# A change to a kernel

A Trainium2 kernel in Tile for eight cores. Each change is traced through the code before it is run; then its result is given, and at the end why.

## The inputs

From the reference program:

~~~python
kernel_name = 'mk_seq_postln_d1_jaxref_r8_bc137d'
~~~

The reference program's inputs, by name, type and shape, before any split over the cores:

~~~text
L0_attn_x: bfloat16 [4, 1024, 128]
L0_attn_W_in: bfloat16 [384, 128]
L0_attn_W_out: bfloat16 [128, 192]
L0_attn_conv_w: bfloat16 [192, 1, 3]
L0_attn_conv_b: bfloat16 [192]
L0_attn_dt_w: bfloat16 [192, 192]
L0_attn_dt_b: bfloat16 [192]
L0_attn_A: bfloat16 [192]
L0_attn_Dp: bfloat16 [192]
L0_ffn_gate_w: bfloat16 [8, 128]
L0_ffn_w1: bfloat16 [8, 128, 128]
L0_ffn_b1: bfloat16 [8, 128]
L0_ffn_w2: bfloat16 [8, 128, 128]
L0_ffn_b2: bfloat16 [8, 128]
L0_ffn_w3: bfloat16 [8, 128, 128]
L0_ffn_b3: bfloat16 [8, 128]
L0_ffn_sw1: bfloat16 [128, 128]
L0_ffn_sb1: bfloat16 [128]
L0_ffn_sw2: bfloat16 [128, 128]
L0_ffn_sb2: bfloat16 [128]
L0_ffn_sw3: bfloat16 [128, 128]
L0_ffn_sb3: bfloat16 [128]
~~~

## The kernel

This version passes the check below.

~~~python
import concourse.tile as tile
from concourse import mybir, bass
from concourse.libnrt import PhysicalAddress, get_fabric, logical_to_physical_core_id
BF = mybir.dt.bfloat16
F32 = mybir.dt.float32
ET = mybir.EngineType
OP = mybir.AluOpType
AF = mybir.ActivationFunctionType
AX = mybir.AxisListType
NARM = 128
def input_shard_spec():
    return {}
def _pa(arm, r):
    base = arm.logical - arm.logical % 8
    return PhysicalAddress.from_phys(
        logical_to_physical_core_id(base + r, arm.node_id_4), node_id=arm.node_id_4
    )
def _mask(a, b):
    return get_fabric().get_dma_mask(a.rid, int(a.se_id), b.rid, int(b.se_id))
def _first(m, n):
    return sum(1 << i for i in [i for i in range(16) if m >> i & 1][:n])
def kernel(tc, ins, outs):
    nc = tc.nc
    out = outs[0]
    I = {k.replace("L0_attn_", "").replace("L0_ffn_", ""): v for k, v in ins.items()}
    xf = I["x"][:, :, :].rearrange("b l d -> (b l) d")
    of = out[:, :, :].rearrange("b l d -> (b l) d")
    act = nc.scalar.activation
    mm = nc.tensor.matmul
    V = nc.vector
    G = nc.gpsimd
    with tc.tile_pool(name="sb", bufs=1) as sb, tc.tile_pool(name="wk", bufs=4) as wk, \
            tc.psum_pool(name="ps", bufs=1) as ps, \
            tc.manual_schedule(engines={ET.PE, ET.Activation, ET.DVE, ET.Pool, ET.SP}):
        nth = [0]
        def psum(tag, dt=F32, cols=512):
            if tag == "h3":
                nth[0] += 1
                tag = "h3" + "abc"[nth[0] % 3]
            return ps.tile([128, cols], dt, name="ps_" + tag, tag=tag, bufs=2 if tag in ("h1", "y") else 1)
        def T(shape, name, dt=BF):
            return sb.tile(shape, dt, name=name)
        xin = T([128, 2, 2, 128], "xin")
        xh = T([2, 128], "xh")
        allo = T([128, 8, 4, 128], "allo")
        car = T([128, 3], "car", F32)
        carr = T([128, 3], "carr", F32)
        cars = T([128, 2], "cars", F32)
        fold = T([128, 128], "fold", F32)
        shift = T([128, 128], "shift", F32)
        win = T([96, 4, 128], "win")
        cwb = T([128, 192, 3], "cwb")
        dtw = T([96, 2, 192], "dtw")
        wo = T([128, 192], "wo")
        vr = T([4, 192], "vr")
        vf = T([128, 2, 4], "vf", F32)
        bcol = T([128, 2, 9], "bcol")
        ge = T([8, 128], "ge")
        gec = T([8, 128], "gec")
        gw = T([128, 8], "gw")
        b2 = T([128, 128], "b2")
        w1 = T([128, 9, 128], "w1")
        w3 = T([128, 9, 128], "w3")
        w2r = T([128, 9, 128], "w2r")
        w2 = T([128, 9, 128], "w2")
        w2m = T([128, 9], "w2m", F32)
        b2r = T([128, 128], "b2r")
        b2m = T([128, 1], "b2m", F32)
        ident = T([128, 128], "ident")
        cen = T([128, 128], "cen")
        zz = T([128, 512], "zz")
        ct = T([128, 512], "ct")
        eps = T([128, 1], "eps", F32)
        def dummies(n, dep=None):
            p = psum("cb")
            for _ in range(n):
                mm(p[:], lhsT=zz[:, 0:128] if dep is None else dep, rhs=zz[:], start=True, stop=True)
        V.memset(xh[:], 0.0)
        G.dma_start(out=cwb[:], in_=I["conv_w"][:, :, :].rearrange("(a e) o k -> a (e o) k", a=1).to_broadcast([128, 192, 3]))
        for arm in tc.SwitchCoreId([ET.SP], n=NARM):
            r = arm.logical % 8
            nc.sync.dma_start(out=xin[:], in_=xf[r * 512:(r + 1) * 512, :].rearrange("(h p s) d -> p h s d", h=2, s=2))
            row = (r + 1) * 512 if r % 2 == 0 else r * 512 - 1
            dst = 1 if r % 2 == 0 else 0
            nc.sync.dma_start(out=xh[dst:dst + 1, :], in_=xf[row:row + 1, :])
        winr = I["W_in"][:, :].rearrange("(j p) d -> p j d", p=96)
        nc.scalar.preload_act_table(AF.Silu)
        nc.scalar.dma_start(out=win[:, 2:4, :], in_=winr[:, 2:4, :])
        nc.scalar.dma_start(out=win[:, 0:2, :], in_=winr[:, 0:2, :])
        V.memset(zz[:], 0.0)
        V.memset(ident[:], 1.0)
        dummies(4)
        G.affine_select(out=ident[:], in_=ident[:], compare_op=OP.is_equal, fill=0.0, base=0,
                        pattern=[[-1, 128]], channel_multiplier=1)
        for i, nm in enumerate(["conv_b", "dt_b", "A", "Dp"]):
            G.dma_start(out=vr[i:i + 1, :], in_=I[nm][:].rearrange("(o c) -> o c", o=1))
        conv_b, dt_b, Aw, Dp = (vf[:, :, i] for i in range(4))
        nc.sync.dma_start(out=dtw[:], in_=I["dt_w"][:, :].rearrange("(j p) c -> p j c", p=96))
        nc.sync.dma_start(out=wo[:], in_=I["W_out"][:, :])
        nc.sync.dma_start(out=ge[:], in_=I["gate_w"][:, :])
        V.memset(carr[:], 0.0)
        V.memset(eps[:], 1e-5)
        V.memset(b2r[:], 0.0)
        V.memset(ct[:], 1.0)
        wT = T([128, 4, 192], "wT")
        xT = T([128, 514], "xT")
        px = [psum(tag, BF, 1024) for tag in ("h3", "y")]
        for t in range(4):
            nc.tensor.transpose(px[t // 2][:, t % 2 * 128:(t % 2 + 1) * 128], xin[:, t // 2, t % 2, :], ident[:])
        pz = psum("h1", BF, 1024)
        for i in range(2, 4):
            nc.tensor.transpose(pz[:, (i - 2) * 96:(i - 1) * 96], win[:, i, :], ident[:96, :96])
        dummies(1)
        pw = psum("h3", BF, 1024)
        for i in range(2):
            nc.tensor.transpose(pw[:, i * 96:(i + 1) * 96], win[:, i, :], ident[:96, :96])
        nc.tensor.transpose(pw[:, 192:194], xh[:], ident[:2, :2])
        for h, copy in ((0, nc.scalar.copy), (1, nc.vector.tensor_copy)):
            copy(xT[:, 1 + 256 * h:257 + 256 * h].rearrange("d (p s) -> d s p", s=2),
                 px[h][:, 0:256].rearrange("d (s p) -> d s p", s=2))
        V.tensor_copy(out=wT[:, 3, :], in_=pz[:, 0:192])
        for k in (1, 0, 2):
            V.tensor_tensor(out=wT[:, k, :], in0=pw[:, 0:192], in1=cwb[:, :, k], op=OP.mult)
            if k == 1:
                for i in range(2):
                    V.tensor_copy(out=xT[:, 513 * i:513 * i + 1], in_=pw[:, 192 + i:193 + i])
        V.tensor_scalar(out=cen[:], in0=ident[:], scalar1=-1.0 / 128, scalar2=None, op0=OP.add)
        xc, sz, dt, ae, u, w, cs, q, y1, pp = (T([128, 768], nm) for nm in ("xc", "sz", "dt", "ae", "u", "w", "cs", "q", "y1", "pp"))
        dwT = T([128, 3, 192], "dwT")
        woT = T([128, 3, 136], "woT")
        woD = T([128, 3, 136], "woD")
        woC = T([128, 3, 136], "woC")
        G.memset(dwT[:, 1:3, :], 0.0)
        G.memset(woT[:, 1:3, :], 0.0)
        COL = [slice(0, 512), slice(512, 768)]
        J = [slice(0, 1), slice(1, 3)]
        LOW = [slice(0, 64), slice(64, 128)]
        def proj(p, j, ks):
            for k in ks:
                st = dict(start=(k == ks[0]), stop=(k == ks[-1]))
                lo = min(k, 2) if k < 3 else 1
                if j == 0:
                    mm(p[:], lhsT=wT[:, k, 0:128], rhs=xT[:, lo:lo + 512], **st)
                else:
                    for h in range(2):
                        mm(p[LOW[h], 0:256], lhsT=wT[:, k, 128:192], rhs=xT[:, lo + 256 * h:lo + 256 * h + 256], **st)
        for j in range(2):
            p = psum("h3")
            proj(p, j, (3,))
            act(sz[:, COL[j]], p[:, 0:512 - 256 * j], AF.Silu)
        pv = psum("cb", BF, 1024)
        nc.tensor.transpose(pv[:, 0:4], vr[:, 0:128], ident[:4, :4])
        for h in range(2):
            nc.tensor.transpose(pv[LOW[h], 4:8], vr[:, 128:192], ident[:4, :4])
        V.tensor_copy(out=vf[:], in_=pv[:, 0:8].rearrange("p (j i) -> p j i", i=4))
        for j in range(2):
            p = psum("h1")
            proj(p, j, (1, 0, 2))
            act(xc[:, COL[j]], p[:, 0:512 - 256 * j], AF.Silu, bias=conv_b[:, j:j + 1])
        pd = psum("cb", BF, 1024)
        for ej in range(2):
            nc.tensor.transpose(pd[:, ej * 96:(ej + 1) * 96], dtw[:, ej, 0:128], ident[:96, :96])
            for h in range(2):
                nc.tensor.transpose(pd[LOW[h], 192 + ej * 96:192 + (ej + 1) * 96], dtw[:, ej, 128:192], ident[:96, :96])
        def wo_times(p, rhs, n):
            mm(p[:, 0:n], lhsT=wo[:, 0:128], rhs=rhs, start=True, stop=True)
            for h in range(2):
                mm(p[LOW[h], n:2 * n], lhsT=wo[:, 128:192], rhs=rhs, start=True, stop=True)
        po = psum("y")
        wo_times(po, cen[:], 128)
        def parts(dst, src, n):
            V.tensor_copy(out=dst[:, 0], in_=src[:, 0:n])
            for h in range(2):
                V.tensor_copy(out=dst[LOW[h], 1 + h], in_=src[LOW[h], n:2 * n])
        parts(dwT, pd, 192)
        parts(woT[:, :, 0:128], po, 128)
        for i in range(2):
            G.tensor_tensor(out=fold[:, LOW[i]], in0=ident[:, 0:64], in1=ident[:, 64:128], op=OP.add)
        G.memset(shift[:, 0:64], 0.0)
        G.tensor_copy(out=shift[:, 64:128], in_=ident[:, 0:64])
        gst, gmv = T([8, 6], "gst", F32), T([8, 2], "gmv", F32)
        V.bn_stats(out=gst[:], in_=ge[:])
        V.bn_aggr(out=gmv[:], in_=gst[:])
        V.tensor_scalar(out=gec[:], in0=ge[:], scalar1=gmv[:, 0:1], scalar2=None, op0=OP.subtract)
        p = psum("h1")
        mm(p[:], lhsT=dwT[:, 0, 0:128], rhs=xc[:, 0:512], start=True, stop=False)
        for h in range(2):
            mm(p[:, 256 * h:256 * h + 256], lhsT=dwT[:, 1 + h, 0:128], rhs=xc[:, 512:768], start=False, stop=h == 1)
        act(dt[:, COL[0]], p[:], AF.Softplus, bias=dt_b[:, 0:1])
        p = psum("h1")
        for h in range(2):
            mm(p[LOW[h], 0:256], lhsT=dwT[:, 0, 128:192], rhs=xc[:, 256 * h:256 * h + 256], start=True, stop=False)
            mm(p[LOW[h], 0:256], lhsT=dwT[:, 1 + h, 128:192], rhs=xc[:, 512:768], start=False, stop=True)
        act(dt[:, COL[1]], p[:, 0:256], AF.Softplus, bias=dt_b[:, 1:2])
        nc.scalar.preload_act_table_set("natural_log_exp_and_others")
        pg = psum("y", BF, 1024)
        nc.tensor.transpose(pg[:, 0:8], gec[:], ident[:8, :8])
        V.tensor_copy(out=gw[:], in_=pg[:, 0:8])
        pg = psum("h3")
        wo_times(pg, gw[:], 8)
        parts(woT[:, :, 128:136], pg, 8)
        for t, nm in ((w2r, "w2"), (w1, "w1"), (w3, "w3")):
            nc.sync.dma_start(out=t[:, 8, :], in_=I["s" + nm][:, :])
            nc.sync.dma_start(out=t[:, 0:8, :], in_=I[nm][:, :, :].rearrange("e d f -> d e f"))
            if t is w2r:
                G.dma_start(out=b2r[0:8, :], in_=I["b2"][:, :])
                G.dma_start(out=b2r[8:9, :], in_=I["sb2"][:].rearrange("(o f) -> o f", o=1))
        for i, (a, s) in enumerate([("b1", "sb1"), ("b3", "sb3")]):
            G.dma_start(out=bcol[:, i, 0:8], in_=I[a][:, :].rearrange("e f -> f e"))
            G.dma_start(out=bcol[:, i, 8:9], in_=I[s][:].rearrange("(f o) -> f o", o=1))
        cc_cm = tc.collective(replica_groups=[list(range(8))], shared_outs=[carr[:], allo[:]], sems=5)
        cc = cc_cm.__enter__()
        rs = cc.sems[0]
        H = [slice(0, 256), slice(256, 512)]
        for j in range(2):
            G.tensor_tensor(out=pp[:, COL[j]], in0=xc[:, COL[j]], in1=sz[:, COL[j]], op=OP.mult)
            V.tensor_scalar(out=woD[:, J[j], :], in0=woT[:, J[j], :], scalar1=Dp[:, j:j + 1], scalar2=None, op0=OP.mult)
        vs = [psum(tag)[:, 0:128] for tag in ("y", "h3", "y", "h3")]
        lg = [psum("h1"), psum("h3")]
        def vo(t):
            return vs[t]
        def lgt(t):
            return lg[t // 2][:, t % 2 * 8:(t % 2 + 1) * 8]
        def out_proj(t, ch, wgt, stop=False, js=(0, 1)):
            h, o = t // 2, t % 2
            lw = [(ch[:, tok(t)], wgt[:, 0]), (ch[:, 512 + o:768:2], wgt[:, 1 + h])]
            for j in js:
                mm(vo(t), lhsT=lw[j][0], rhs=lw[j][1][:, 0:128], start=False, stop=stop and j == js[-1])
            for j in js:
                mm(lgt(t), lhsT=lw[j][0], rhs=lw[j][1][:, 128:136], start=False, stop=stop and j == js[-1] and t % 2 == 1)
        def tok(t, lo=0):
            return slice(lo + 256 * (t // 2) + t % 2, lo + 256 * (t // 2) + 256, 2)
        for t in range(4):
            mm(vo(t), lhsT=xT[:, tok(t, 1)], rhs=cen[:], start=True, stop=False)
            mm(lgt(t), lhsT=xT[:, tok(t, 1)], rhs=gw[:], start=(t % 2 == 0), stop=False)
        dummies(13)
        for t in range(4):
            out_proj(t, pp, woD)
        dummies(3)
        for j in range(2):
            act(ae[:, COL[j]], dt[:, COL[j]], AF.Exp, scale=Aw[:, j:j + 1])
            V.tensor_tensor(out=u[:, COL[j]], in0=xc[:, COL[j]], in1=dt[:, COL[j]], op=OP.mult)
        V.reduce_sum(out=w2m[:], in_=w2r[:], axis=AX.X)
        V.tensor_scalar(out=w2m[:], in0=w2m[:], scalar1=-1.0 / 128, scalar2=None, op0=OP.mult)
        def center(e):
            act(w2[:, e, :], w2r[:, e, :], AF.Identity, bias=w2m[:, e:e + 1])
        for e in range(5):
            center(e)
        H = [slice(0, 256), slice(256, 512), slice(512, 768)]
        for i in (0, 1, 2):
            V.scalar_tensor_tensor(out=w[:, H[i]], in0=u[:, H[i]], scalar=1.0, in1=ae[:, H[i]],
                                   op0=OP.mult, op1=OP.mult, accum_out=car[:, i:i + 1])
        for i in (0, 2):
            G.tensor_tensor(out=q[:, H[i]], in0=ae[:, H[i]], in1=sz[:, H[i]], op=OP.mult)
        for arm in tc.SwitchCoreId([ET.Pool], n=NARM):
            r = arm.logical % 8
            if r % 2 == 0:
                pa = _pa(arm, r ^ 1)
                cc.remote_dma(carr[:], car[:], remote_sem=rs, pid=pa.pnc, routing_id=pa.rid,
                              dma_engine_mask=_first(_mask(arm.pa, pa), 1))
        for arm in tc.SwitchCoreId([ET.Pool], n=NARM):
            if arm.logical % 2:
                cc.wait_inc(rs, 1, acquire=[carr[:]])
        G.tensor_tensor(out=cars[:, 0:1], in0=carr[:, 0:1], in1=carr[:, 1:2], op=OP.add)
        pcar = psum("cb")
        mm(pcar[:, 0:1], lhsT=shift[:], rhs=car[:, 2:3], start=True, stop=False)
        mm(pcar[:, 0:1], lhsT=fold[:], rhs=carr[:, 2:3], start=False, stop=True)
        G.tensor_tensor(out=q[:, H[1]], in0=ae[:, H[1]], in1=sz[:, H[1]], op=OP.mult)
        act(woC[:, J[0], :], woT[:, J[0], :], AF.Copy, scale=cars[:, 0:1])
        nc.scalar.copy(cars[:, 1:2], pcar[:, 0:1])
        act(woC[:, J[1], :], woT[:, J[1], :], AF.Copy, scale=cars[:, 1:2])
        for e in range(5, 9):
            G.tensor_scalar(out=w2[:, e, :], in0=w2r[:, e, :], scalar1=w2m[:, e:e + 1], scalar2=None, op0=OP.add)
        def scan(i):
            V.tensor_tensor_scan(out=cs[:, H[i]], data0=w[:, H[i]], data1=w[:, H[i]],
                                 initial=car[:, 0:1] if i == 1 else 0.0, op0=OP.add, op1=OP.bypass)
        def carried(h):
            for t in (2 * h, 2 * h + 1):
                out_proj(t, q, woC)
        class LN:
            def __init__(self, src, dst, nm, rstd=None):
                self.src, self.dst = [p[:, 0:128] for p in src], dst
                self.st = T([128, 2, 6], nm + "st", F32)
                self.mv = T([128, 2, 2], nm + "mv", F32)
                self.lv = T([128, 2], nm + "lv", F32)
                self.rstd = T([128, 2], nm + "rs", F32) if rstd is None else rstd
            def stats(self, on_act=(1,)):
                for t in range(2):
                    if t in on_act:
                        act(junk[:], self.src[t], AF.Square, scale=128 ** -0.5, accum_out=self.mv[:, t, 1:2])
                    else:
                        V.bn_stats(out=self.st[:, t, :], in_=self.src[t])
                        V.bn_aggr(out=self.mv[:, t, :], in_=self.st[:, t, :])
            def scales(self):
                act(self.lv[:], self.mv[:, :, 1], AF.Ln, bias=eps[:])
                act(self.rstd[:], self.lv[:], AF.Exp, scale=-0.5)
            def norm2(self, on_act=(1,)):
                for t in range(2):
                    if t in on_act:
                        act(self.dst[:, t, :], self.src[t], AF.Copy, scale=self.rstd[:, t:t + 1])
                    else:
                        V.tensor_scalar(out=self.dst[:, t, :], in0=self.src[t], scalar1=self.rstd[:, t:t + 1], scalar2=None,
                                        op0=OP.mult)
        junk = T([128, 128], "junk")
        x1 = T([128, 4, 128], "x1")
        rs4 = T([128, 4], "rs4", F32)
        x1T = T([128, 512], "x1T")
        L1 = [LN(vs[2 * h:2 * h + 2], x1[:, 2 * h:2 * h + 2], "a%d" % h, rs4[:, 2 * h:2 * h + 2]) for h in range(2)]
        def x1t(h):
            pt = psum("h1", BF, 1024)
            for t in range(2):
                nc.tensor.transpose(pt[:, t * 128:(t + 1) * 128], x1[:, 2 * h + t, :], ident[:])
            return pt
        yo = T([128, 4, 128], "yo")
        def send():
            for arm in tc.SwitchCoreId([ET.Pool], n=NARM):
                r = arm.logical % 8
                pa = _pa(arm, 0)
                def m(s):
                    k = _mask(_pa(arm, s), pa)
                    return k
                for h in range(2):
                    sl = slice(2 * h, 2 * h + 2)
                    if r != 0:
                        cc.remote_dma(allo[:, r, sl], yo[:, sl], remote_sem=cc.sems[1 + 2 * h + (r > 3)],
                                      pid=pa.pnc, routing_id=pa.rid, dma_engine_mask=m(r))
                    else:
                        for i, (lo, hi) in enumerate(((1, 4), (4, 8))):
                            cc.wait_inc(cc.sems[1 + 2 * h + i], sum(bin(m(s)).count("1") for s in range(lo, hi)),
                                        acquire=[allo[:, lo:hi, sl]])
        ofr = of[:, :].rearrange("(r h p s) d -> p r h s d", p=128, h=2, s=2)
        def store():
            for arm in tc.SwitchCoreId([ET.SP], n=NARM):
                if arm.logical % 8 == 0:
                    own = of[0:512, :].rearrange("(h p s) d -> p h s d", h=2, s=2)
                    yor = yo[:].rearrange("p (h s) d -> p h s d", h=2)
                    for h in range(2):
                        nc.sync.dma_start(out=own[:, h], in_=yor[:, h])
                        for lo, hi in ((1, 4), (4, 8)):
                            nc.sync.dma_start(out=ofr[:, lo:hi, h], in_=allo[:, lo:hi, 2 * h:2 * h + 2])
        bc = [128, 2, 8]
        mx, dl, ex, mk, cf = (T([128, 4, 8], nm, F32) for nm in ("mx", "dl", "ex", "mk", "cf"))
        sm, rsm = T([128, 4], "sm", F32), T([128, 4], "rsm", F32)
        c16 = T([128, 4, 8], "c16")
        def top(h):
            rr = lg[h][:, 0:16].rearrange("p (t e) -> p t e", e=8)
            hs = slice(2 * h, 2 * h + 2)
            for t in range(2):
                V.max(out=mx[:, 2 * h + t, :], in_=rr[:, t, :])
            V.tensor_tensor(out=dl[:, hs], in0=rr, in1=mx[:, hs, 0:1].to_broadcast(bc), op=OP.subtract)
        def top2(h):
            rr = lg[h][:, 0:16].rearrange("p (t e) -> p t e", e=8)
            hs = slice(2 * h, 2 * h + 2)
            V.tensor_tensor(out=mk[:, hs], in0=rr, in1=mx[:, hs, 1:2].to_broadcast(bc), op=OP.is_ge)
        def first(x):
            return x[:].rearrange("p (i f) -> p i f", f=256)[:, 0:3:2, :]
        scan(0)
        scan(2)
        carried(0)
        V.tensor_tensor(out=first(y1), in0=first(cs), in1=first(q), op=OP.mult)
        for t in (0, 1):
            out_proj(t, y1, woT, True)
        L1[0].stats((0, 1))
        L1[0].scales()
        carried(1)
        for t in (2, 3):
            out_proj(t, y1, woT, False, (1,))
        dummies(4)
        scan(1)
        L1[0].norm2((0, 1))
        V.tensor_tensor(out=y1[:, H[1]], in0=cs[:, H[1]], in1=q[:, H[1]], op=OP.mult)
        for t in (2, 3):
            out_proj(t, y1, woT, True, (0,))
        pt = x1t(0)
        top(0)
        top2(0)
        L1[1].stats()
        V.tensor_copy(out=x1T[:, H[0]], in_=pt[:, 0:256])
        L1[1].scales()
        top(1)
        dummies(1)
        H3ACT = (7,)
        P, S, g, cbs = {}, {}, {}, {}
        def p1(e, sl=slice(0, 512), tag="h1"):
            P.setdefault(e, [None, None])
            if P[e][0] is None:
                P[e][0] = psum(tag)
            mm(P[e][0][:, sl], lhsT=w1[:, e, :], rhs=x1T[:, sl], start=True, stop=True)
        def p3(e, sl=slice(0, 512)):
            P.setdefault(e, [None, None])
            if P[e][1] is None:
                P[e][1] = psum("h3")
            mm(P[e][1][:, sl], lhsT=w3[:, e, :], rhs=x1T[:, sl], start=True, stop=True)
        p1(0, H[0], "y")
        p3(0, H[0])
        p1(1, H[0])
        V.tensor_tensor(out=dl[:], in0=dl[:], in1=rs4[:].unsqueeze(2).to_broadcast([128, 4, 8]), op=OP.mult)
        L1[1].norm2()
        act(ex[:], dl[:], AF.Exp)
        nc.scalar.preload_act_table(AF.Silu)
        dummies(1)
        pt = x1t(1)
        p3(1, H[0])
        p3(2, H[0])
        top2(1)
        V.reduce_sum(out=sm[:], in_=ex[:], axis=AX.X)
        V.tensor_tensor(out=cf[:], in0=ex[:], in1=mk[:], op=OP.mult)
        V.reciprocal(out=rsm[:], in_=sm[:])
        V.tensor_tensor(out=c16[:], in0=cf[:], in1=rsm[:].unsqueeze(2).to_broadcast([128, 4, 8]), op=OP.mult)
        V.tensor_copy(out=x1T[:, H[1]], in_=pt[:, 0:256])
        V.reduce_sum(out=b2m[:], in_=b2r[:], axis=AX.X)
        G.tensor_scalar(out=b2m[:], in0=b2m[:], scalar1=-1.0 / 128, scalar2=None, op0=OP.mult)
        G.tensor_scalar(out=b2[:], in0=b2r[:], scalar1=b2m[:], scalar2=None, op0=OP.add)
        ys = []
        def yt(t):
            return ys[t]
        def residual(t, tag):
            ys.append(psum(tag)[:, 0:128])
            mm(yt(t), lhsT=x1T[:, t * 128:(t + 1) * 128], rhs=ident[:], start=True, stop=False)
        def bias2(t):
            mm(yt(t), lhsT=ct[:, t * 128:(t + 1) * 128], rhs=b2[:], start=False, stop=False)
        def issue_silu(e):
            S[e] = wk.tile([128, 512], BF, name="s1", tag="s1")
            act(S[e][:], P[e][0][:], AF.Silu, bias=bcol[:, 0, e:e + 1])
        def h3_act(e):
            h3 = wk.tile([128, 512], BF, name="h3e", tag="h3e")
            act(h3[:], P[e][1][:], AF.Identity, bias=bcol[:, 1, e:e + 1])
            P[e] = [P[e][0], h3, P[e][1]]
        def glu(e, sl=slice(0, 512)):
            if e not in g:
                g[e] = wk.tile([128, 512], BF, name="g", tag="g", bufs=9)
            if e in H3ACT:
                V.tensor_tensor(out=g[e][:, sl], in0=P[e][1][:, sl], in1=S[e][:, sl], op=OP.mult)
            else:
                V.scalar_tensor_tensor(out=g[e][:, sl], in0=P[e][1][:, sl], scalar=bcol[:, 1, e:e + 1], in1=S[e][:, sl],
                                       op0=OP.add, op1=OP.mult)
        gc = {}
        def scale(e, eng, sl=slice(0, 512)):
            if e not in gc:
                gc[e] = wk.tile([128, 512], BF, name="gc", tag="gc", bufs=8)
            eng.tensor_tensor(out=gc[e][:, sl], in0=g[e][:, sl], in1=cbs[e][:, sl], op=OP.mult)
        def down(e, tiles=range(4), stop=False):
            for t in tiles:
                mm(yt(t), lhsT=gc.get(e, g[e])[:, t * 128:(t + 1) * 128], rhs=w2[:, e, :], start=False, stop=stop)
        half = [slice(0, 256), slice(256, 512)]
        pc = psum("cb", BF, 1024)
        cbd = T([128, 6, 512], "cbd")
        def bcast(e, dst):
            for t in range(4):
                nc.tensor.transpose(dst[:, t * 128:(t + 1) * 128], c16[:, t, e:e + 1].to_broadcast([128, 128]), ident[:])
        bk = psum("y", BF, 1024)
        bcast(0, bk)
        V.tensor_copy(out=cbd[:, 0, :], in_=bk[:, 0:512])
        p1(0, H[1])
        issue_silu(0)
        for t in range(4):
            nc.tensor.transpose(pc[:8, t * 128:(t + 1) * 128], c16[:, t, :], ident[:])
        V.tensor_copy(out=ct[0:8, :], in_=pc[:8, 0:512])
        for e in (1, 2, 3, 5, 4):
            nc.sync.dma_start(out=cbd[:, e, :], in_=ct[e:e + 1, :].unsqueeze(1).to_broadcast([1, 128, 512]))
        for e in range(6):
            cbs[e] = cbd[:, e, :]
        p1(1, H[1])
        issue_silu(1)
        p3(0, H[1])
        glu(0)
        scale(0, G)
        p1(2)
        issue_silu(2)
        p3(1, H[1])
        bk = psum("cb", BF, 1024)
        for e in (6, 7):
            cbs[e] = bk[:, (e - 6) * 512:(e - 5) * 512]
        bcast(6, cbs[6])
        residual(0, "y")
        bias2(0)
        glu(1)
        scale(1, G)
        p1(3)
        issue_silu(3)
        p3(2, H[1])
        bcast(7, cbs[7])
        glu(2)
        p1(4)
        issue_silu(4)
        p3(3)
        glu(3)
        p1(5)
        issue_silu(5)
        p3(4)
        glu(4)
        residual(1, "y")
        bias2(1)
        for h in range(2):
            for e in (2, 3, 4):
                scale(e, G, half[h])
        p1(6)
        issue_silu(6)
        p3(5)
        glu(5)
        p1(7)
        issue_silu(7)
        p3(6)
        glu(6)
        p1(8)
        issue_silu(8)
        p3(7)
        h3_act(7)
        down(0, (0, 1))
        p3(8)
        down(1, (0, 1))
        nc.scalar.preload_act_table_set("natural_log_exp_and_others")
        for t in (2, 3):
            residual(t, "h1")
            bias2(t)
        down(0, (2, 3))
        down(1, (2, 3))
        A, B = (0, 1), (2, 3)
        scale(5, V, half[0])
        scale(6, V, half[0])
        glu(8, half[0])
        glu(7, half[0])
        scale(5, V, half[1])
        scale(7, V, half[0])
        scale(6, V, half[1])
        down(2, A)
        down(5, A)
        down(3, A)
        down(6, A)
        for t in A:
            down(4, (t,))
            down(8, (t,))
            down(7, (t,), True)
        L2 = [LN([yt(2 * h), yt(2 * h + 1)], yo[:, 2 * h:2 * h + 2], "b%d" % h) for h in range(2)]
        L2[0].stats()
        L2[0].scales()
        glu(7, half[1])
        down(2, B)
        down(5, B)
        down(6, B)
        down(3, B)
        down(4, B)
        glu(8, half[1])
        scale(7, V, half[1])
        for t in B:
            down(8, (t,))
            down(7, (t,), True)
        L2[0].norm2()
        L2[1].stats()
        L2[1].scales()
        L2[1].norm2()
        send()
        store()
        cc_cm.__exit__(None, None, None)
~~~

## The check

Each version is built for the chip and then run in the instruction-level simulator with its race detector on. The run must end, and the outputs must be finite and agree with the reference within bounds. A version can fail by a data race, a semaphore race, a deadlock, NaN or inf, wrong values, a read of memory that it has not written, or a refusal by the build. The simulator fills memory that was never written with NaN and refuses most reads of bytes that still belong to an earlier tile. Tile gives a tile its slot at its first write; tiles of one tag take their slots in the order in which the code first writes them, while other ready work may be reordered; a deadlock over slots is found when the kernel is built.

## Change 1, to the kernel above

~~~diff
--- before.py
+++ after.py
@@ -52,8 +52,8 @@
         cwb = T([128, 192, 3], "cwb")
         dtw = T([96, 2, 192], "dtw")
         wo = T([128, 192], "wo")
-        vr = T([4, 192], "vr")
-        vf = T([128, 2, 4], "vf", F32)
+        vr0, vr = T([1, 192], "vr0"), T([3, 192], "vr")
+        vf0, vf = T([128, 2], "vf0", F32), T([128, 2, 3], "vf", F32)
         bcol = T([128, 2, 9], "bcol")
         ge = T([8, 128], "ge")
         gec = T([8, 128], "gec")
@@ -76,6 +76,7 @@
             for _ in range(n):
                 mm(p[:], lhsT=zz[:, 0:128] if dep is None else dep, rhs=zz[:], start=True, stop=True)
         V.memset(xh[:], 0.0)
+        G.dma_start(out=vr0[:], in_=I["conv_b"][:].rearrange("(o c) -> o c", o=1))
         G.dma_start(out=cwb[:], in_=I["conv_w"][:, :, :].rearrange("(a e) o k -> a (e o) k", a=1).to_broadcast([128, 192, 3]))
         for arm in tc.SwitchCoreId([ET.SP], n=NARM):
             r = arm.logical % 8
@@ -85,16 +86,15 @@
             nc.sync.dma_start(out=xh[dst:dst + 1, :], in_=xf[row:row + 1, :])
         winr = I["W_in"][:, :].rearrange("(j p) d -> p j d", p=96)
         nc.scalar.preload_act_table(AF.Silu)
-        nc.scalar.dma_start(out=win[:, 2:4, :], in_=winr[:, 2:4, :])
-        nc.scalar.dma_start(out=win[:, 0:2, :], in_=winr[:, 0:2, :])
+        nc.scalar.dma_start(out=win[:], in_=winr)
         V.memset(zz[:], 0.0)
         V.memset(ident[:], 1.0)
         dummies(4)
         G.affine_select(out=ident[:], in_=ident[:], compare_op=OP.is_equal, fill=0.0, base=0,
                         pattern=[[-1, 128]], channel_multiplier=1)
-        for i, nm in enumerate(["conv_b", "dt_b", "A", "Dp"]):
+        for i, nm in enumerate(["dt_b", "A", "Dp"]):
             G.dma_start(out=vr[i:i + 1, :], in_=I[nm][:].rearrange("(o c) -> o c", o=1))
-        conv_b, dt_b, Aw, Dp = (vf[:, :, i] for i in range(4))
+        conv_b, dt_b, Aw, Dp = [vf0] + [vf[:, :, i] for i in range(3)]
         nc.sync.dma_start(out=dtw[:], in_=I["dt_w"][:, :].rearrange("(j p) c -> p j c", p=96))
         nc.sync.dma_start(out=wo[:], in_=I["W_out"][:, :])
         nc.sync.dma_start(out=ge[:], in_=I["gate_w"][:, :])
@@ -102,6 +102,7 @@
         V.memset(eps[:], 1e-5)
         V.memset(b2r[:], 0.0)
         V.memset(ct[:], 1.0)
+        junk = T([128, 128], "junk")
         wT = T([128, 4, 192], "wT")
         xT = T([128, 514], "xT")
         px = [psum(tag, BF, 1024) for tag in ("h3", "y")]
@@ -148,15 +149,18 @@
             p = psum("h3")
             proj(p, j, (3,))
             act(sz[:, COL[j]], p[:, 0:512 - 256 * j], AF.Silu)
-        pv = psum("cb", BF, 1024)
-        nc.tensor.transpose(pv[:, 0:4], vr[:, 0:128], ident[:4, :4])
-        for h in range(2):
-            nc.tensor.transpose(pv[LOW[h], 4:8], vr[:, 128:192], ident[:4, :4])
-        V.tensor_copy(out=vf[:], in_=pv[:, 0:8].rearrange("p (j i) -> p j i", i=4))
+        def spread(dst, rows, n):
+            pv = psum("cb", BF, 1024)
+            nc.tensor.transpose(pv[:, 0:n], rows[:, 0:128], ident[:n, :n])
+            for h in range(2):
+                nc.tensor.transpose(pv[LOW[h], 4:4 + n], rows[:, 128:192], ident[:n, :n])
+            V.tensor_copy(out=dst, in_=pv[:, 0:8].rearrange("p (j i) -> p j i", i=4)[:, :, 0:n])
+        spread(vf0[:].unsqueeze(2), vr0, 1)
         for j in range(2):
             p = psum("h1")
             proj(p, j, (1, 0, 2))
             act(xc[:, COL[j]], p[:, 0:512 - 256 * j], AF.Silu, bias=conv_b[:, j:j + 1])
+        spread(vf[:], vr, 3)
         pd = psum("cb", BF, 1024)
         for ej in range(2):
             nc.tensor.transpose(pd[:, ej * 96:(ej + 1) * 96], dtw[:, ej, 0:128], ident[:96, :96])
@@ -178,6 +182,8 @@
             G.tensor_tensor(out=fold[:, LOW[i]], in0=ident[:, 0:64], in1=ident[:, 64:128], op=OP.add)
         G.memset(shift[:, 0:64], 0.0)
         G.tensor_copy(out=shift[:, 64:128], in_=ident[:, 0:64])
+        V.reduce_sum(out=w2m[:, 0:4], in_=w2r[:, 0:4, :], axis=AX.X)
+        V.tensor_scalar(out=w2m[:, 0:4], in0=w2m[:, 0:4], scalar1=-1.0 / 128, scalar2=None, op0=OP.mult)
         gst, gmv = T([8, 6], "gst", F32), T([8, 2], "gmv", F32)
         V.bn_stats(out=gst[:], in_=ge[:])
         V.bn_aggr(out=gmv[:], in_=gst[:])
@@ -233,19 +239,15 @@
         for t in range(4):
             mm(vo(t), lhsT=xT[:, tok(t, 1)], rhs=cen[:], start=True, stop=False)
             mm(lgt(t), lhsT=xT[:, tok(t, 1)], rhs=gw[:], start=(t % 2 == 0), stop=False)
-        dummies(13)
+        dummies(2)
         for t in range(4):
             out_proj(t, pp, woD)
-        dummies(3)
+        dummies(8)
         for j in range(2):
             act(ae[:, COL[j]], dt[:, COL[j]], AF.Exp, scale=Aw[:, j:j + 1])
             V.tensor_tensor(out=u[:, COL[j]], in0=xc[:, COL[j]], in1=dt[:, COL[j]], op=OP.mult)
-        V.reduce_sum(out=w2m[:], in_=w2r[:], axis=AX.X)
-        V.tensor_scalar(out=w2m[:], in0=w2m[:], scalar1=-1.0 / 128, scalar2=None, op0=OP.mult)
-        def center(e):
-            act(w2[:, e, :], w2r[:, e, :], AF.Identity, bias=w2m[:, e:e + 1])
-        for e in range(5):
-            center(e)
+        for e in range(4, 9):
+            act(junk[:], w2r[:, e, :], AF.Copy, scale=-1.0 / 128, accum_out=w2m[:, e:e + 1])
         H = [slice(0, 256), slice(256, 512), slice(512, 768)]
         for i in (0, 1, 2):
             V.scalar_tensor_tensor(out=w[:, H[i]], in0=u[:, H[i]], scalar=1.0, in1=ae[:, H[i]],
@@ -269,7 +271,7 @@
         act(woC[:, J[0], :], woT[:, J[0], :], AF.Copy, scale=cars[:, 0:1])
         nc.scalar.copy(cars[:, 1:2], pcar[:, 0:1])
         act(woC[:, J[1], :], woT[:, J[1], :], AF.Copy, scale=cars[:, 1:2])
-        for e in range(5, 9):
+        for e in range(9):
             G.tensor_scalar(out=w2[:, e, :], in0=w2r[:, e, :], scalar1=w2m[:, e:e + 1], scalar2=None, op0=OP.add)
         def scan(i):
             V.tensor_tensor_scan(out=cs[:, H[i]], data0=w[:, H[i]], data1=w[:, H[i]],
@@ -301,7 +303,6 @@
                     else:
                         V.tensor_scalar(out=self.dst[:, t, :], in0=self.src[t], scalar1=self.rstd[:, t:t + 1], scalar2=None,
                                         op0=OP.mult)
-        junk = T([128, 128], "junk")
         x1 = T([128, 4, 128], "x1")
         rs4 = T([128, 4], "rs4", F32)
         x1T = T([128, 512], "x1T")
~~~

### Trace

1. Hunks in order.
 - Hunk 1: `vr` [4,192] becomes `vr0` [1,192] plus `vr` [3,192]; `vf` [128,2,4] becomes `vf0` [128,2] plus `vf` [128,2,3].
 - Hunk 2: a Pool DMA of `conv_b` into `vr0`, ahead of the `cwb` DMA.
 - Hunk 3: one DMA for all of `win` instead of two; the `vr` loop covers three names; `conv_b` becomes the tile `vf0`, and the other three names become columns 0 to 2 of `vf`.
 - Hunk 4: `junk` is declared earlier.
 - Hunk 5: `spread(dst, rows, n)` replaces the single `pv` block. It is called with n=1 before the `xc` projections and n=3 after them; each call takes tag `cb`.
 - Hunk 6: `V.reduce_sum` of `w2r[:, 0:4, :]` into `w2m[:, 0:4]` and its scaling, between the `shift` copy and `gst`.
 - Hunk 7: dummy counts 13 and 3 become 2 and 8; the full `w2m` sum and `center` go; ScalarE accumulates `w2m[:, 4:9]`.
 - Hunk 8: the Pool loop that writes `w2` covers range(9) instead of 5 to 8.
 - Hunk 9: the old `junk` declaration goes.

2. Bias rows. `vr0` is one row at partition 0, written by one DMA of 192 elements. `vr[i:i+1, :]` for i=0,1,2 takes dt_b, A and Dp. `conv_b, dt_b, Aw, Dp = [vf0] + [vf[:, :, i] for i in range(3)]` has four values for four names. `conv_b[:, j:j + 1]` indexes a [128,2] tile and gives [128,1], as the ACTIVATE bias needs. Names and shapes agree.

3. `spread` with n=1. The first transpose takes [1,128] to `pv[:, 0:1]`, with identity `ident[:1, :1]`. The other two put [1,64] into `pv[LOW[h], 4:5]`, for partitions 0 to 63 and 64 to 127. The copy reads columns 0 and 4 only: the `(j i)` view with i=4, sliced `[:, :, 0:1]`, is [128,2,1], and `vf0[:].unsqueeze(2)` is [128,2,1].
 Does the odd count spoil a read column? The Trainium skill's PSUM page states that a 2-byte transpose writes two slots as one word and pairs a last lone slot with zero. Columns 0 and 4 are at bytes 0 and 8, so each is the low half of its word, and the zero goes to columns 1 and 5. Neither is read. With n=3, columns 0 to 2 and 4 to 6 hold data, and the padding goes to 3 and 7, also not read. The values survive.

4. Does the extra `cb` tile close a wait cycle? The PE order is spread(1), proj j=0, proj j=1, spread(3), then the `pd` transposes. Tag `cb` has one buffer. Spread(3) needs the `vf0` copy done, and VectorE issues that right after what it already had queued; it depends only on spread(1). `pd` needs the `vf` copy, which depends only on spread(3). On VectorE the order is vf0 copy, vf copy, parts of `dwT`. Each wait points back to earlier work, so no cycle forms.
 The first reader of `vf` is the Softplus bias `dt_b[:, 0:1]`, after spread(3) in the text. The reader of `vf0` is the `xc` Silu, after spread(1). Both follow their writers.

5. `win` DMA. `nc.scalar.dma_start(out=win[:], in_=winr)` moves [96,4,128] on both sides, covering both old slices. All four `win[:, i, :]` transposes come later. Nothing is left unwritten.

6. `w2m` columns 0 to 3. The new lines are `V.reduce_sum(out=w2m[:, 0:4], in_=w2r[:, 0:4, :], axis=AX.X)` and the scaling by -1/128. Shapes: [128,4,128] reduced over the last axis gives [128,4], both in SBUF, legal for VectorE.
 Who has written `w2r` before this line? The tile is made by `w2r = T([128, 9, 128], "w2r")`, which writes nothing. The only writers are in the loop `for t, nm in ((w2r, "w2"), (w1, "w1"), (w3, "w3")):`, at `nc.sync.dma_start(out=t[:, 8, :], ...)` and `nc.sync.dma_start(out=t[:, 0:8, :], ...)`.
 That loop stands after `parts(woT[:, :, 128:136], pg, 8)`. The new sum stands before `V.bn_stats(out=gst[:], in_=ge[:])`. Between the two lie the gate statistics, both Softplus groups, the table preload, the `gw` transpose and `wo_times`. The diff adds the sum in the early place and does not move the DMA.

7. Could the dependency tracking still place the load first? Dependencies come from the access history in traced order. When the sum is traced, `w2r` has no earlier write, so there is no read-after-write edge to wait on. The later DMA then sees an earlier reader of `t[:, 0:8, :]`, giving write-after-read: the load waits for the sum, which is the wrong way round. VectorE is also in the manual schedule, so the sum keeps its traced place before the gate work.
 Could another tile have filled those bytes? `sb` has bufs=1 and `w2r` is its own tag in an open pool; moreover a tile gets its slot at its first write, and that write is the later DMA. At the sum `w2r[:, 0:4, :]` has no data of its own on any schedule. This is a read of memory never written, NaN in the simulator if it executes at all.

8. In the version before, the full `V.reduce_sum(out=w2m[:], in_=w2r[:], axis=AX.X)` stood after the `ae`/`u` loop, well after the DMA loop, so the edge pointed from load to sum. The relocation across the load is what removes it.

9. `w2m` columns 4 to 8. `act(junk[:], w2r[:, e, :], AF.Copy, scale=-1.0 / 128, accum_out=w2m[:, e:e + 1])` runs e=4,...,8 and stands after the DMA. Each accumulates 128 scaled values into one fp32 column, giving minus the mean. `junk` is [128,128] bf16, written only by ScalarE, never read, and now declared before its first use. Columns 0:4 and 4:9 meet without gap or overlap. This half is sound.

10. `w2` on Pool. The loop e=0..8 uses `w2r[:, e, :]` and scalar `w2m[:, e:e + 1]`, all in SBUF. Every column `down` uses is written. For e=0 to 3 the scalar comes from step 6, so even a run that got past the read would carry those bad columns into `w2` and the outputs.

11. Dummy counts. `dummies(2)` and `dummies(8)` each take one `cb` tile as before; only the number of matmuls onto it changes. No result reads them.

12. Weighing. The bias split, the single `win` load and the ScalarE accumulations close. The moved sum reads `w2r` ahead of its only load in traced order, certain on every schedule. It is met first as an unwritten read; NaN in `w2` would only follow from it, and a refusal while building would be for that same read. The forecast is a failure as a read of never-written memory at `V.reduce_sum(out=w2m[:, 0:4], ...)`.

Verdict before the run: it reads memory that it has not written, or goes out of bounds (chance of passing: 3 in 100).

### Result

The version read memory that it had not written, or went out of bounds.

~~~text
concourse.bass_interp.WorkerFailure: Worker process crashed during simulation: 1 (exit code 1), 2 (exit code 1), 3 (exit code 1), 4 (exit code 1), 5 (exit code 1), 6 (exit code 1), 7 (exit code 1), 8 (exit code 1)
Worker 1 raised RuntimeError: Attempt to read data for sbuf tensor w2r_128 (id: 29) accessed memory that's uninitialized
(The other workers' errors are in this exception's `raised`, and on stderr.)
~~~

## Trying a fix

Step 6 found this fault: the message's `w2r_128` is the tile `w2r`, read unwritten by the sum into `w2m[:, 0:4]`. A repair must trace the sum after the loads. The place of the old full sum does that without moving DMA traffic.

~~~diff
--- before.py
+++ after.py
@@ -183,6 +183,4 @@
         G.memset(shift[:, 0:64], 0.0)
         G.tensor_copy(out=shift[:, 64:128], in_=ident[:, 0:64])
-        V.reduce_sum(out=w2m[:, 0:4], in_=w2r[:, 0:4, :], axis=AX.X)
-        V.tensor_scalar(out=w2m[:, 0:4], in0=w2m[:, 0:4], scalar1=-1.0 / 128, scalar2=None, op0=OP.mult)
         gst, gmv = T([8, 6], "gst", F32), T([8, 2], "gmv", F32)
         V.bn_stats(out=gst[:], in_=ge[:])
@@ -247,4 +245,6 @@
             act(ae[:, COL[j]], dt[:, COL[j]], AF.Exp, scale=Aw[:, j:j + 1])
             V.tensor_tensor(out=u[:, COL[j]], in0=xc[:, COL[j]], in1=dt[:, COL[j]], op=OP.mult)
+        V.reduce_sum(out=w2m[:, 0:4], in_=w2r[:, 0:4, :], axis=AX.X)
+        V.tensor_scalar(out=w2m[:, 0:4], in0=w2m[:, 0:4], scalar1=-1.0 / 128, scalar2=None, op0=OP.mult)
         for e in range(4, 9):
             act(junk[:], w2r[:, e, :], AF.Copy, scale=-1.0 / 128, accum_out=w2m[:, e:e + 1])
~~~

The sum now follows both `w2r` loads in traced order, so it waits for them, and Pool still reads `w2m` later. The split between VectorE and ScalarE stays, over disjoint columns. No tile or slot is added. The remaining risk is a second fault behind the first, in the ScalarE `accum_out` lines or in Pool's longer loop. Both use forms the passing kernel already has, so a pass is likely. Chance of passing: 91 in 100.

The patched version passed the check.

The pass confirms that the sum, traced after its load, is correct; the patched version was not run on a chip. The patch cures the fault but gives up the early sum; hoisting the load loop above the sum would keep it. The forecast's "waits for them" is too wide: `w2r[:, 0:4, :]` overlaps only the `t[:, 0:8, :]` load. Its "forms the passing kernel already has" misses that ScalarE's `accum_out` stood only with `AF.Square`, not `AF.Copy`.

## Why change 1 failed

The deciding rule comes from the code order together with the message: outside loops, Tile itself gives a read of an SBUF tile a read-after-write wait only on writes traced before it. Formerly the full sum stood after the load loop, which protected it. On a chip (not run) the early sum would take whatever bytes lay there, so the means in `w2m[:, 0:4]` and the centred `w2` for experts 0 to 3 would depend on those bytes.

The trace in hindsight. The forecast before the run was right. Step 6 decided it by finding the load loop after the sum, and step 7 by showing that the edge runs from sum to load. Step 12's doubt whether a refusal while building might come first is settled: the simulator stopped it. The pass agrees with steps 3 and 4 on `spread` and with step 9 on the accumulations, since the patched version keeps those lines.

To carry over. When an instruction that reads a tile is moved earlier, find the writes of the bytes it reads and check that they still stand before it in the code, since a write traced later gives the read nothing to wait for.
